# A change to a kernel

A Trainium2 kernel in raw Bass. Each change is traced through the code before it is run; then its result is given, and at the end why.

## The inputs

From the reference program:

~~~python
kernel_name = 'mk_decoder_postln_d2_seqx_r8_bf7d46'
~~~

The reference program's inputs, by name, type and shape:

~~~text
x: float32 [32, 128, 128]
ctx_1024: float32 [32, 128, 128]
fside_BxSx4_0: float32 [32, 128, 4]
L0_attn_Wq: float32 [128, 128]
L0_attn_bq: float32 [128]
L0_attn_Wk: float32 [32, 128]
L0_attn_bk: float32 [32]
L0_attn_Wv: float32 [32, 128]
L0_attn_bv: float32 [32]
L0_attn_Wo: float32 [128, 128]
L0_attn_bo: float32 [128]
L0_xattn_Wq: float32 [128, 1024]
L0_xattn_Wk: float32 [128, 1024]
L0_xattn_Wv: float32 [128, 1024]
L0_xattn_Wo: float32 [1024, 128]
L0_ffn_switch_w: float32 [128, 8]
L0_ffn_switch_b: float32 [8]
L0_ffn_w1: float32 [8, 128, 512]
L0_ffn_b1: float32 [8, 512]
L0_ffn_w2: float32 [8, 512, 128]
L0_ffn_b2: float32 [8, 128]
L1_attn_w_qkv: float32 [3072, 128]
L1_attn_w_out: float32 [128, 1024]
L1_attn_b_out: float32 [128]
L1_xattn_Wq: float32 [1024, 128]
L1_xattn_bq: float32 [1024]
L1_xattn_Wk: float32 [1024, 128]
L1_xattn_bk: float32 [1024]
L1_xattn_Wv: float32 [1024, 128]
L1_xattn_bv: float32 [1024]
L1_xattn_Wo: float32 [128, 1024]
L1_xattn_bo: float32 [128]
L1_xattn_Wg: float32 [16, 8]
L1_xattn_bg: float32 [16]
L1_ffn_router_w: float32 [128, 8]
L1_ffn_router_b: float32 [8]
L1_ffn_w1: float32 [8, 128, 512]
L1_ffn_b1: float32 [8, 512]
L1_ffn_w2: float32 [8, 512, 128]
L1_ffn_b2: float32 [8, 128]
~~~

## The kernel

This version passes the check below. Parts that the changes do not touch are left out, as marked.

~~~python
from contextlib import ExitStack
import numpy as np
import concourse.bass as bass
from concourse import mybir
F32 = mybir.dt.float32
BF16 = mybir.dt.bfloat16
ALU = mybir.AluOpType
ACT = mybir.ActivationFunctionType
AX = mybir.AxisListType
NB = 32
S = 128
D = 128
# ... lines 13 to 18 left out
TB = 512
NT = NB * S // TB
TT = TB // S
EPS = 1e-5
CLIP = 1e-6
NEG = -1e30
# ... lines 25 to 30 stand in the diff
        self.stack = stack
        self.dram = dram
        self.sems = []
        self.started = nc.alloc_semaphore("started")
        self.x_all = self.sb("x_all", [128, NB * D])
        self.xT_all = self.sb("xT_all", [128, NB * S])
# ... lines 37 to 41 left out
        self.half = self.sb("half", [128, 1])
        self.dve_mark = self.sb("dve_mark", [128, 1])
    def sb(self, name, shape, dt=F32, stack=None):
        return (stack or self.stack).enter_context(self.nc.sbuf_tensor(name, shape, dt))
    def ps(self, name, stack, shape=(128, 512), dt=F32):
        return stack.enter_context(self.nc.psum_tensor(name, list(shape), dt))
    def sem(self, name):
        handle = self.nc.alloc_semaphore(name)
        self.sems.append(handle)
        return handle
# ... lines 52 to 58 left out
def loads(n, b, par):
    return 8 * n * (b - par + 2)
def in_pairs(eng, batch, drain):
# ... lines 62 to 70 left out
def first_apart(eng, n, step):
    step(0)
    with eng.Fori(1, n) as i:
        step(i)
def broadcast_rows(ap, n):
    return bass.AP(tensor=ap.tensor, offset=ap.offset, ap=[[0, n]] + [list(p) for p in ap.ap])
def setup_phase(core):
    nc = core.nc
    s_consts = core.sem("consts_loaded")
    with nc.Block() as block:
        @block.sync
        def _(sp):
            sp.dma_start(core.ident[:, :], core.dram["identity"]).then_inc(s_consts, 16)
            sp.wait_ge(s_consts, 16)
        @block.gpsimd
        def _(pool):
            pool.memset(core.half_power[:, :], -0.5)
            pool.memset(core.zeros[:, :], 0.0)
            pool.memset(core.half[:, :], 0.5)
            pool.memset(core.eps_tile[:, :], EPS).then_inc(core.started, 1)
            pool.wait_ge(core.started, 1)
# ... lines 92 to 225 stand in the diff
        self.name = name
        self.bias = bias
        self.router = router
        self.res = core.sb(name + "_res", [128, D], stack=st)
        self.stats = core.sb(name + "_stats", [128, 6], stack=st)
        self.mv = core.sb(name + "_mv", [128, 2], stack=st)
        self.vpe = core.sb(name + "_vpe", [128, 1], stack=st)
        self.rstd = core.sb(name + "_rstd", [128, 1], stack=st)
        self.xn = core.sb(name + "_xn", [128, 2, D], stack=st)
        self.xs = core.sb(name + "_xTs", [128, S], stack=st)
# ... lines 236 to 246 left out
    def residual(self, v, b, y, x_in):
        k = 3 + (self.bias is not None)
        v.wait_ge(self.out_ready, b + 1)
        v.tensor_tensor(self.res[:, :], y, x_in, ALU.add).then_inc(self.res_step, 1)
        v.wait_ge(self.res_step, k * b + 1)
        if self.bias is not None:
            v.tensor_tensor(self.res[:, :], self.res[:, :], self.bias, ALU.add).then_inc(self.res_step, 1)
# ... lines 254 to 265 left out
    def normalise(self, v, b, par):
        v.wait_ge(self.rstd_ready, b + 1)
        v.tensor_scalar(self.xn[:, par, :], self.res[:, :], self.mv[:, 0:1], self.rstd[:, 0:1],
                        ALU.subtract, ALU.mult).then_inc(self.xn_ready, 1)
    def keep(self, pool, b, par):
        pool.wait_ge(self.xn_ready, b + 1)
        pool.tensor_copy(self.core.x_all[:, bass.ts(b, D)], self.xn[:, par, :]).then_inc(self.xn_kept, 1)
# ... lines 273 to 277 left out
    def move_xT(self, act, b, bank):
        act.wait_ge(self.x_turned, b + 1)
        act.wait_ge(self.xT_kept, b + 1)
        act.activation(self.xs[:, :], bank[:, 0:S], ACT.Copy).then_inc(self.x_moved, 1)
    def keep_T(self, pool, b):
        pool.wait_ge(self.x_moved, b + 1)
        pool.tensor_copy(self.core.xT_all[:, bass.ts(b, S)], self.xs[:, :]).then_inc(self.xT_kept, 1)
# ... lines 285 to 290 left out
    def move_logits(self, v, b):
# ... lines 292 to 294 left out
        v.tensor_tensor(self.core.logits_all[:, bass.ts(b, E)], self.bank[:, S:S + E], self.router[1],
                        ALU.add).then_inc(self.logits_moved, 1)
# ... lines 297 to 300 left out
def attention_phase(core, name, kind, hd, scale, out_bias, router, weights, emb=None):
    nc, dram = core.nc, core.dram
# ... lines 303 to 308 left out
    st = ExitStack()
    def head(g, i):
        return (HC * i + g) if rope else (8 * (g // 2) + 2 * i + g % 2)
    with st:
        sb = lambda n, shape, dt=F32: core.sb(f"{name}_{n}", shape, dt, stack=st)
        sem = lambda n: core.sem(f"{name}_{n}")
# ... lines 315 to 331 left out
        bias = sb("out_bias", [128, D]) if out_bias else None
        rw = sb("router_w", [128, E]) if router else None
        rb = sb("router_b", [128, E]) if router else None
        if rope:
# ... lines 336 to 344 left out
            src = sb("xT_in", [128, 2, S])
        else:
# ... lines 347 to 349 left out
            src = sb("cT_in", [128, 2, S])
        if boxes:
# ... lines 352 to 361 left out
            feats = sb("feats", [128, 2, 8, S])
            s_bg = sem("box_bias_step")
            s_feats = [sem(f"feats_loaded{k}") for k in range(2)]
# ... lines 365 to 390 left out
        if rope:
            wl += [(wqkv[:, :], dram["a0_wqkv"]), (bqkv[:, :], broadcast_rows(dram["a0_bqkv"], 128)),
                   (cos[:, :], dram["rope_cos"]), (sin[:, :], dram["rope_sin"]),
                   (wo[:, 0, :], dram["a0_wo"]),
                   (bias[:, :], broadcast_rows(dram["a0_bo"], 128))]
        else:
            wl += [(wq[:, :], dram[weights + "_wq"]), (wk[:, :], dram[weights + "_wk"]),
                   (wv[:, :], dram[weights + "_wv"]),
                   (wo[:, :, :], dram[weights + "_wo"].rearrange("(c p) n -> p c n", p=128))]
        if boxes:
            wl += [(bq[:, :], dram["x1_bq"]), (bk[:, :], dram["x1_bk"]), (bv[:, :], dram["x1_bv"]),
                   (bias[:, :], broadcast_rows(dram["x1_bo"], 128)),
                   (wbox[:, :, :].rearrange("p h j -> p (h j)"), dram["x1_wbox_sel"]),
                   (bg_row[:, :], broadcast_rows(dram["x1_bg"], 1))]
        if router:
            wl += [(rw[:, :], dram[router + "_w"]), (rb[:, :], broadcast_rows(dram[router + "_b"], 128))]
        n_w = len(wl)
        HALVES = 1 if rope else 2
        FILLS = [2, 1] if rope else [3, 3]
        with nc.Block() as block:
            @block.sync
# ... lines 412 to 418 stand in the diff
                        sp.dma_start(src[:, par, :], dram["xT"][bass.ds(b, 1), :, :]
                                     .rearrange("a p n -> p (a n)")).then_inc(s_src[par], 16)
                    else:
# ... lines 422 to 438 stand in the diff
                    if isinstance(b, int) and FILLS[k] * b + n == 0:
                        return
                    pe.wait_ge(s_mov[k], FILLS[k] * b + n)
                def project(b, par, part):
                    if rope:
                        if part == 0:
                            pe.wait_ge(s_src[par], loads(1, b, par))
                            fill(0, b, 0)
                            pe.matmul(bank_j[0][:, 0:192], src[:, par, :], wqkv[:, :], start=True, stop=True)\
# ... lines 448 to 463 left out
                    if part == 0:
                        pe.wait_ge(s_src[par], loads(1, b, par))
                    if part == 3:
                        return
                    for k in range(2):
# ... lines 469 to 476 left out
                        else:
                            mm = pe.matmul(bank_j[k][:, :], src[:, par, :], wv[:, k * 512:(k + 1) * 512],
                                           start=True, stop=True)
                        mm.then_inc(s_prj[k], 1)
                def scores(b, par, g, first):
# ... lines 482 to 485 left out
                        pe.wait_ge(s_shift, t - 1)
                    for i in range(HG):
                        h = head(g, i)
                        c, r = h // HC, 128 // HC * (h % HC)
                        mm = pe.matmul(bank_s[g % 2][:, i * S:(i + 1) * S], qT[r:r + hd, par, c, :],
                                       kT[r:r + hd, par, c, :], start=True, stop=True)
# ... lines 492 to 498 stand in the diff
                            for part in range(3):
                                pe.matmul(bank_g[:, i * S:(i + 1) * S], one_row[:, :],
                                          bg_wide[:, part, head(g, i), :], start=(i == 0 and part == 0),
                                          stop=False, skip_group_check=True)
                        for J in range(8):
                            out = bank_g[:, :].rearrange("p (h j) -> p h j", h=HG)[:, :, 16 * J:16 * J + 16]
                            h0 = head(g, 0)
                            mm = pe.matmul(out, feats[:, par, J, :], wbox[:, h0:h0 + 7:2, :],
                                           start=False, stop=(J == 7), skip_group_check=True)
                        mm.then_inc(s_box, 1)
                def turn_probs(b, g):
                    t = G * b + g
                    pe.wait_ge(s_gated if boxes else s_exp, t + 1)
                    if not (isinstance(t, int) and t == 0):
# ... lines 513 to 530 left out
                def turn_context(b, par, half, back):
# ... lines 532 to 534 left out
                    else:
                        pe.wait_ge(s_norm, G * b + 2 * half + 2)
# ... lines 537 to 604 left out
            def _(v):
# ... lines 606 to 611 left out
                if boxes:
                    v.tensor_copy(bv_wide[:, :, :], bv[:, :].rearrange("p (c a) -> p c a", a=1)
                                  .broadcast_to([128, CH, 128])).then_inc(s_bias, 1)
                    v.wait_ge(s_bias, 2)
                    v.tensor_tensor(bias[:, :], bias[:, :], bank_t[:, 0:D], ALU.add).then_inc(s_bias, 1)
# ... lines 617 to 627 left out
                    v.tensor_copy(bg_wide[:, :, :, :],
                                  bg_part[:, :, :].rearrange("p a (h n) -> p a h n", n=1)
                                  .broadcast_to([1, 3, H, S])).then_inc(s_bg, 1)
                def rotate(b, par):
                    R = 6
                    v.wait_ge(s_prj[0], 2 * b + 1)
                    v.tensor_tensor(z[:, :], bank_j[0][:, 0:192], bqkv[:, :], ALU.add).then_inc(s_mov[0], 1)
# ... lines 635 to 646 left out
                    def four(t3):
                        return t3[:, 16:20, :].rearrange("p (k a) d -> p k a d", a=1)\
                            .broadcast_to([128, 4, 4, 8])
                    v.tensor_tensor(kpad[:, :, :, 0:8], four(zc3), four(zs3), ALU.add).then_inc(s_pad, 1)
# ... lines 651 to 674 left out
                def gate(b, g):
# ... lines 676 to 679 left out
                    v.scalar_tensor_tensor(out=p, in0=bank_g[:, :], scalar=CLIP, in1=p,
                                           op0=ALU.max, op1=ALU.mult).then_inc(s_gated, 1)
                def shift(b, g, first):
# ... lines 683 to 689 left out
                    v.tensor_tensor(shifted[:, g % 2, :, :], sc,
                                    top[:, g % 2, :].rearrange("p (h a) -> p h a", a=1)
                                    .broadcast_to([128, HG, S]), ALU.subtract).then_inc(s_shift, 1)
                def scale_context(b, par, g):
# ... lines 694 to 699 left out
                    h0, step = (g, 4) if rope else (head(g, 0), 2)
                    v.tensor_tensor(ctx[:, par, h0:h0 + step * (HG - 1) + 1:step, :], o3[:, :, 0:hd],
                                    inv[:, :].rearrange("p (h a) -> p h a", a=1)
                                    .broadcast_to([128, HG, hd]), ALU.mult).then_inc(s_norm, 1)
# ... lines 704 to 741 left out
            def _(act):
                def empty(b, par, part):
                    if rope:
                        if part == 2:
                            act.wait_ge(s_prj[0], 2 * b + 2)
                            act.activation(kT[:, par, :, :].rearrange("p c n -> p (c n)"), bank_j[0][:, :],
                                           ACT.Copy).then_inc(s_mov[0], 1)
# ... lines 749 to 758 left out
                    if not boxes:
                        act.activation(dst[:, par, 0:4, :].rearrange("p c n -> p (c n)"), bank_j[0][:, :],
                                       ACT.Copy).then_inc(s_mov[0], 1)
                        return
                    for c in range(4):
                        ins = act.activation(dst[:, par, c, :], bank_j[0][:, c * S:(c + 1) * S], ACT.Identity,
                                             bias=(bq, bk)[part][:, c:c + 1])
                    ins.then_inc(s_mov[0], 1)
# ... lines 767 to 770 left out
                def exponentials(b, g, first):
# ... lines 772 to 775 left out
                    act.activation(probs[:, g % 2, :, :].rearrange("p h n -> p (h n)"),
                                   shifted[:, g % 2, :, :].rearrange("p h n -> p (h n)"), ACT.Exp,
                                   scale=scale).then_inc(s_exp, 1)
                def move_context(b, half):
                    act.wait_ge(s_cT, HALVES * b + half + 1)
                    n = CH // HALVES
                    act.activation(ctxT[:, n * half:n * half + n, :].rearrange("p c n -> p (c n)"),
                                   bank_t[:, 0:n * S], ACT.Copy).then_inc(s_cTm, 1)
# ... lines 784 to 810 left out
def pool_batches(pool, tail):
# ... lines 812 to 816 left out
    def pair(i):
# ... lines 818 to 820 left out
def expert_phase(core, name, top2, out):
    nc, dram = core.nc, core.dram
    st = ExitStack()
    with st:
        sb = lambda n, shape, dt=F32: core.sb(f"{name}_{n}", shape, dt, stack=st)
        sem = lambda n: core.sem(f"{name}_{n}")
# ... lines 827 to 858 left out
        s_a = sem("activated")
# ... lines 860 to 865 left out
        s_out = sem("stored")
        func = ACT.Relu if top2 else ACT.Gelu_apprx_tanh
        wp = "f1" if top2 else "f0"
        with nc.Block() as block:
            @block.sync
            def _(sp):
                sp.dma_start(b1[:, :, :].rearrange("p e c -> p (e c)"), dram[wp + "_b1"]).then_inc(s_w, 16)
                sp.dma_start(b2[:, :], dram[wp + "_b2"]).then_inc(s_w, 16)
                sp.dma_start(order[:, :], broadcast_rows(dram["order"], 128)).then_inc(s_w, 16)
                for e in range(E):
                    sp.dma_start(w1[:, e, :], dram[wp + "_w1"][e]).then_inc(s_w, 16)
                    sp.dma_start(w2[:, e, :, :], dram[wp + "_w2"][e].rearrange("(c p) n -> p c n", p=128))\
                        .then_inc(s_w, 16)
                if out is not None:
                    with sp.Fori(0, NT) as i:
                        sp.wait_ge(s_xn, i + 1)
                        sp.dma_start(out[bass.ts(i, TT), :, :].rearrange("b p n -> p b n"),
                                     core.x_all[:, bass.ts(i, TB)].rearrange("p (b n) -> p b n", b=TT))\
                            .then_inc(s_out, 16)
                    sp.wait_ge(s_out, 16 * NT)
            @block.tensor
            def _(pe):
                def values(i, e):
                    pe.wait_ge(s_a, FC * E * i + FC * (e + 1))
# ... lines 890 to 898 left out
                def tokens(i):
                    for e in range(E):
                        for c in range(FC):
                            if e > 0 or not isinstance(i, int):
                                pe.wait_ge(s_a, FC * E * i + FC * (e - 1) + c + 1)
                            pe.matmul(bank_h[c][:, :], w1[:, e, c * 128:(c + 1) * 128],
                                      core.xT_all[:, bass.ts(i, TB)], start=True, stop=True).then_inc(s_h, 1)
# ... lines 906 to 922 left out
            def _(act):
# ... lines 924 to 930 left out
                with act.Fori(0, NT) as i:
                    for e in range(E):
                        for c in range(FC):
                            act.wait_ge(s_h, FC * (E * i + e) + c + 1)
                            act.activation(hid[:, e % 2, c, :], bank_h[c][:, :], func,
                                           bias=b1[:, e, c:c + 1]).then_inc(s_a, 1)
            @block.vector
            def _(v):
                n = 0
                def did(ins):
                    nonlocal n
                    n += 1
                    ins.then_inc(s_gs, 1)
                    v.wait_ge(s_gs, n)
# ... lines 945 to 974 left out
                def tokens(i):
# ... lines 976 to 983 left out
                    v.tensor_tensor(acc[:, :, :].rearrange("p t d -> p (t d)"), bank_b[:, :],
                                    core.x_all[:, bass.ts(i, TB)], ALU.add).then_inc(s_ln, 1)
                    v.wait_ge(s_ln, 3 * i + 1)
                    for e in range(E):
# ... lines 988 to 990 left out
                        for t in range(TT):
                            ins = v.scalar_tensor_tensor(
                                out=acc[:, t, :], in0=bank_y[e % 2][:, t * D:(t + 1) * D],
                                scalar=gcur[:, t, e:e + 1], in1=acc[:, t, :], op0=ALU.mult, op1=ALU.add)
                        ins.then_inc(s_acc, 1)
                    v.wait_ge(s_acc, E * i + E)
                    for t in range(TT):
                        ins = v.bn_stats(stats[:, t, :], acc[:, t, :])
                    ins.then_inc(s_ln, 1)
                    core.wait_apart(v, s_ln, 3 * i + 2)
                    for t in range(TT):
                        ins = v.bn_aggr(mv[:, t, :], stats[:, t, :])
                    ins.then_inc(s_ln, 1)
                    v.wait_ge(s_rs, i + 1)
                    for t in range(TT):
                        ins = v.tensor_scalar(core.x_all[:, bass.ds(i * TB + t * D, D)], acc[:, t, :],
                                              mv[:, t, 0:1], rstd[:, t:t + 1], ALU.subtract, ALU.mult)
                    ins.then_inc(s_xn, 1)
                first_apart(v, NT, tokens)
            @block.gpsimd
            def _(pool):
                with pool.Fori(0, NT) as i:
                    pool.wait_ge(s_ln, 3 * i + 3)
                    pool.tensor_tensor(vpe[:, :], mv[:, :, 1], core.eps_tile[:, :], ALU.add).then_inc(s_eps, 1)
                    pool.wait_ge(s_eps, i + 1)
                    pool.tensor_tensor(rstd[:, :], vpe[:, :], core.half_power[:, :], ALU.pow).then_inc(s_rs, 1)
def block_attention_phase(core):
    nc, dram = core.nc, core.dram
# ... lines 1019 to 1024 left out
    st = ExitStack()
    with st:
        sb = lambda n, shape, dt=F32: core.sb(f"{name}_{n}", shape, dt, stack=st)
        sem = lambda n: core.sem(f"{name}_{n}")
# ... lines 1029 to 1037 left out
        bias = sb("bias", [128, D])
# ... lines 1039 to 1063 left out
        s_in = sem("x_in_turned")
# ... lines 1065 to 1096 left out
        with nc.Block() as block:
            @block.sync
            def _(sp):
                for t, source in wl:
                    sp.dma_start(t, source).then_inc(s_w, 16)
            @block.tensor
            def _(pe):
                def turn_in(b):
                    pe.wait_ge(s_xs, b + 1)
                    pe.transpose(bank_x[:, 0:S], xs[:, :], core.ident[:, :]).then_inc(s_in, 1)
# ... lines 1107 to 1148 left out
                def turn_context(b, par, half, wait):
                    pe.wait_ge(s_norm, G * b + 2 * half + 2)
                    if half == 0 and wait:
# ... lines 1152 to 1201 left out
            def _(act):
                def move_in(b):
                    act.wait_ge(s_in, b + 1)
                    act.activation(xe[:, QX:QX + S], bank_x[:, 0:S], ACT.Copy).then_inc(s_xe, 1)
                def exponentials(b, X):
                    act.wait_ge(s_shift, 2 * b + X + 1)
                    act.activation(probs[:, X, :, :].rearrange("p h n -> p (h n)"),
                                   shifted[:, X, :, :].rearrange("p h n -> p (h n)"), ACT.Exp,
                                   scale=float(HD) ** -0.5).then_inc(s_exp, 1)
                def empty(b, par, f):
                    act.wait_ge(s_prj[0], 5 * b + f // 2 + 1)
                    empty_bank(lambda o, i: act.activation(o, i, ACT.Copy), par, f).then_inc(s_mov[0], 1)
                def move_context(b, half):
                    act.wait_ge(s_cT, 2 * b + half + 1)
                    act.activation(ctxT[:, 4 * half:4 * half + 4, :].rearrange("p c n -> p (c n)"),
                                   bank_t[:, :], ACT.Copy).then_inc(s_cTm, 1)
# ... lines 1218 to 1243 left out
            def _(v):
                def shift(b, X):
# ... lines 1246 to 1248 left out
                    v.tensor_tensor(sc, bank_s[X][:, :].rearrange("p (l h n) -> p l h n", l=2, h=8),
                                    mask[:, :, :].rearrange("p l (h n) -> p l h n", h=1)
                                    .broadcast_to([128, 2, 8, 32]), ALU.add).then_inc(s_sh, 1)
# ... lines 1252 to 1254 left out
                    v.tensor_tensor(shifted[:, X, :, :], shifted[:, X, :, :],
                                    top[:, X, :].rearrange("p (h a) -> p h a", a=1)
                                    .broadcast_to([128, 16, 32]), ALU.subtract).then_inc(s_shift, 1)
                def spread(b, X):
# ... lines 1259 to 1261 left out
                    v.tensor_copy(fine[0:96, X, :, :].rearrange("p h (m a) -> p h m a", a=2),
                                  near.broadcast_to([96, 8, 16, 2])).then_inc(s_fine, 1)
# ... lines 1264 to 1269 left out
                    v.tensor_tensor(f4, f4, far.broadcast_to([96, 8, 8, 4]), ALU.add).then_inc(s_fine, 1)
# ... lines 1271 to 1275 left out
                def scale_context(b, par, g):
# ... lines 1277 to 1279 left out
                    v.tensor_tensor(sums[:, :, :], o3[:, :, HD:VW],
                                    level_w[:, :].rearrange("p (a q) -> p a q", a=1)
                                    .broadcast_to([128, HG, 4]), ALU.mult).then_inc(s_sum, 1)
                    v.wait_ge(s_sum, 4 * t + 1)
                    v.tensor_reduce(inv[:, :], sums[:, :, :], AX.X, ALU.add).then_inc(s_sum, 1)
                    v.wait_ge(s_sum, 4 * t + 2)
                    v.tensor_scalar(inv[:, :], inv[:, :], 1e-8, None, ALU.add).then_inc(s_sum, 1)
                    v.wait_ge(s_sum, 4 * t + 3)
                    v.reciprocal(inv[:, :], inv[:, :]).then_inc(s_sum, 1)
                    v.wait_ge(s_sum, 4 * t + 4)
                    h0 = heads(g)[0]
                    v.tensor_tensor(ctx[:, par, h0:h0 + 7:2, :], o3[:, :, 0:HD],
                                    inv[:, :].rearrange("p (h a) -> p h a", a=1)
                                    .broadcast_to([128, HG, HD]), ALU.mult).then_inc(s_norm, 1)
# ... lines 1294 to 1323 left out
                for par in range(2):
                    v.tensor_copy(val[:, par, :, HD:VW], quad[:, :].rearrange("p (a q) -> p a q", a=1)
                                  .broadcast_to([128, H, 4])).then_inc(s_set, 1)
# ... lines 1327 to 1332 left out
            def _(pool):
                def copy_in(b):
                    pool.tensor_copy(xs[:, :], core.x_all[:, bass.ts(b, D)]).then_inc(s_xs, 1)
                def half(n):
                    return core.half[:, :].broadcast_to([128, n])
                def pool_x(b):
                    x = xe[:, QX:QX + S]
                    pool.wait_ge(s_xe, b + 1)
                    pool.tensor_tensor(pairs[:, :], x[:, 0:S:2], x[:, 1:S:2], ALU.add).then_inc(s_pool, 1)
                    pool.wait_ge(s_pool, 4 * b + 1)
                    pool.tensor_tensor(pairs[:, :], pairs[:, :], half(64), ALU.mult).then_inc(s_pool, 1)
# ... lines 1344 to 1351 left out
                    for a, p0 in ((0, 16), (32, 48), (k0, 0), (k0 + 32, 0), (k0 + 64, 32)):
                        ins = pool.tensor_copy(xe[:, a:a + 16], pairs[:, p0:p0 + 16])
                    ins.then_inc(s_pool, 1)
# ... lines 1355 to 1361 left out
                def batch(b, par, back, more):
# ... lines 1363 to 1370 left out
                    if more and not (isinstance(b, int) and b == NB - 2):
                        pool.wait_ge(s_in, b + 2)
# ... lines 1373 to 1386 left out
def decoder_kernel(nc, dram, out, emb):
    stack = ExitStack()
    with stack:
        core = Core(nc, stack, dram)
# ... lines 1391 to 1402 left out
        attention_phase(core, "l1x", "boxes", 64, float(64) ** -0.5, True, "f1_router", "x1", emb)
        core.end_phase()
        expert_phase(core, "l1f", True, out)
def constants():
    f = np.float32
    c = {"identity": np.eye(128, dtype=f)}
    inv_freq = (f(1.0) / f(10000.0) ** (np.arange(0, 8, 2, dtype=f) / f(8))).astype(f)
    ang = (np.arange(S, dtype=f)[:, None] * inv_freq[None, :]).astype(f)
    cos, sin = np.cos(ang).astype(f), np.sin(ang).astype(f)
    c["rope_cos"] = np.concatenate([cos, cos], 1)
    c["rope_sin"] = np.concatenate([-sin, sin], 1)
    c["order"] = np.arange(E, 0, -1).astype(f)
    r = np.arange(32)
    near = (r[:, None] // 16 == r[None, :] // 16) & (r[None, :] <= r[:, None])
    far = r[:, None] // 16 == r[None, :] // 16
    m = np.where(np.concatenate([near, far], 1), 0.0, NEG).astype(f)
    c["level_mask"] = np.tile(m, (4, 1))
    q = np.arange(128) // 32
# ... lines 1421 to 1431 stand in the diff
    x, ctx, box = np.asarray(x), np.asarray(ctx_1024), np.asarray(fside_BxSx4_0)
# ... lines 1433 to 1442 stand in the diff
    c["a0_bo"] = a["L0_attn_bo"]
    for k in ("q", "k", "v", "o"):
        c["x0_w" + k] = a["L0_xattn_W" + k]
        c["x1_w" + k] = a["L1_xattn_W" + k].T
    qkv = a["L1_attn_w_qkv"]
    for i, k in enumerate("qkv"):
# ... lines 1449 to 1451 left out
    for k in ("q", "k", "v"):
        c["x1_b" + k] = a["L1_xattn_b" + k].reshape(8, 128).T
# ... lines 1454 to 1456 left out
    sel = np.zeros((8, 16, H, 16), np.float32)
    for j in range(16):
        sel[:, j, :, j] = wg.T
    c["x1_wbox_sel"] = sel.reshape(128, H * 16)
    for p, n in (("f0", "L0_ffn_"), ("f1", "L1_ffn_")):
# ... lines 1462 to 1464 left out
        c[p + "_b1"] = a[n + "b1"].reshape(E, FC, 128).transpose(2, 0, 1).reshape(128, E * FC)
    c.update(constants())
    return {k: np.ascontiguousarray(v) for k, v in c.items()}
def kernel(**inputs):
    import concourse.bacc as bacc
    from concourse.bass_utils import run_bass_kernel_spmd
    nc = bacc.Bacc("TRN2", target_bir_lowering=False, num_devices=1)
    arrays = {"in_" + k: v for k, v in host_arrays(**inputs).items()}
# ... lines 1473 to 1479 stand in the diff
~~~

## The check

Each version is built for the chip and then run in the instruction-level simulator with its race detector on. The run must end, and the outputs must be finite and agree with the reference within bounds. A version can fail by a data race, a semaphore race, a deadlock, NaN or inf, wrong values, a read of memory that it has not written, or a refusal by the build. The simulator fills memory that was never written with NaN and refuses most reads of bytes that still belong to an earlier tile. The race detector takes semaphore waits and drains, with what follows from them, as order. Queue order serves between TensorE's matmuls and transposes, except in the row-tile case below; on another engine it does not order a compute instruction's write after an earlier compute instruction's read, whatever the distance. It also counts as data races, when nothing orders them, two engines on one PSUM bank and 32-partition quadrant, reads included; two matmuls from different row tiles of one tiling mode into one bank and quadrant; and two Pool instructions in which different Q7 cores both read or both write the same 16 partitions, the cores being counted from each operand's start partition. A wait on an engine's compute instruction covers its earlier compute instructions. Most reads of SBUF or PSUM bytes last written under another tensor's name are refused, padding included.

## Change 1, to the kernel above

~~~diff
--- before.py
+++ after.py
@@ -25,6 +25,7 @@
 TWO_PI_HI = 6.28125
 TWO_PI_LO = 2 * np.pi - 6.28125
 MAGIC = 1.5 * 2.0 ** 23
+ANGLE_MAX = 3.1415925
 class Core:
     def __init__(self, nc, stack, dram):
         self.nc = nc
@@ -92,134 +93,156 @@
 def geometry_phase(core, emb):
     nc, dram = core.nc, core.dram
     NJ = 8
-    W = NJ * S
+    PB = NB // 2
+    NQ = PB // 2
+    W = 2 * NJ * S
+    K = 64
     st = ExitStack()
     with st:
-        lo = core.sb("box_lo", [128, NB * S], stack=st)
-        hi = core.sb("box_hi", [128, NB * S], stack=st)
-        size = core.sb("box_size", [128, NB * S], stack=st)
-        lo_j = core.sb("box_lo_j", [128, NB * NJ], stack=st)
-        hi_j = core.sb("box_hi_j", [128, NB * NJ], stack=st)
-        tmp_j = core.sb("tmp_j", [128, NB * NJ], stack=st)
-        con = core.sb("geo_consts", [128, 8], stack=st)
-        pair = core.sb("geo_pair", [128, 2, W], stack=st)
-        turns = core.sb("geo_turns", [128, 2, W], stack=st)
-        feat = core.sb("geo_feat", [128, 2, W], stack=st)
-        s_in = core.sem("boxes_loaded")
+        sb = lambda n, shape: core.sb("geo_" + n, shape, stack=st)
+        lo = sb("lo", [128, PB * S])
+        hi = sb("hi", [128, PB * S])
+        size = sb("size", [128, PB * S])
+        lo_j = sb("lo_j", [128, PB * NJ])
+        hi_j = sb("hi_j", [128, PB * NJ])
+        size_j = sb("size_j", [128, PB * NJ])
+        magic = sb("magic", [128, 2])
+        quarter = sb("quarter", [128, 1])
+        pos = sb("pos", [128, 2, W])
+        turns = sb("turns", [128, 2, W])
+        angle = sb("angle", [128, W])
+        feat = sb("feat", [128, 2, 2, W])
+        s_in = core.sem("geo_boxes_loaded")
         s_pre = core.sem("geo_prepared")
-        s_diff = core.sem("geo_diff")
-        s_ratio = core.sem("geo_ratio")
-        s_log = core.sem("geo_log")
-        s_v = core.sem("geo_step")
-        s_angle = core.sem("geo_angle")
-        s_feat = core.sem("geo_feature")
+        s_prelog = core.sem("geo_log_sizes")
+        s_d = core.sem("geo_distance_step")
+        s_dist = core.sem("geo_distance_ready")
+        s_a = core.sem("geo_log_step")
+        s_turns = core.sem("geo_turns_ready")
+        s_r = core.sem("geo_reduce_step")
+        s_angle = core.sem("geo_angle_ready")
+        s_abs = core.sem("geo_abs_ready")
+        s_feat = core.sem("geo_features_ready")
         s_out = [core.sem(f"geo_stored{k}") for k in range(2)]
-        LO_W, HI_W, OFF, IS_POS, IS_RATIO, FLOOR, PHASE, PHASE_TURNS = range(8)
-        def c(k):
-            return con[:, k:k + 1]
-        def grid(t, b):
-            return t[:, bass.ts(b, S)].rearrange("p (a n) -> p a n", a=1).broadcast_to([128, NJ, S])
-        def cols(t, b):
-            return t[:, bass.ts(b, NJ)].rearrange("p (n a) -> p n a", a=1).broadcast_to([128, NJ, S])
-        def tile(t, par):
-            return t[:, par, :].rearrange("p (n m) -> p n m", n=NJ)
+        def grid(t, q, rows):
+            return t[0:rows, bass.ts(q, 2 * S)].rearrange("p (c a n) -> p c a n", c=2, a=1)\
+                .broadcast_to([rows, 2, NJ, S])
+        def cols(t, q, rows):
+            return t[0:rows, bass.ts(q, 2 * NJ)].rearrange("p (c n a) -> p c n a", c=2, a=1)\
+                .broadcast_to([rows, 2, NJ, S])
+        def four(t, par, rows):
+            return t[0:rows, par, :].rearrange("p (c n m) -> p c n m", c=2, n=NJ)
+        def steps(eng, front, back):
+            front(0, 0)
+            front(1, 1)
+            back(0, 0)
+            with eng.Fori(1, NQ // 2) as i:
+                front(2 * i, 0)
+                back(2 * i - 1, 1)
+                front(2 * i + 1, 1)
+                back(2 * i, 0)
+            back(NQ - 1, 1)
         with nc.Block() as block:
             @block.sync
             def _(sp):
-                n = 0
-                for d in range(8):
-                    for t, side in ((lo, 0), (hi, 1)):
-                        src = dram["boxesT"][:, 2 * side + d % 2, :]
-                        sp.dma_start(t[16 * d:16 * d + 16, :].rearrange("p (b n) -> p b n", b=NB),
-                                     broadcast_rows(src, 16)).then_inc(s_in, 16)
+                for kind in range(2):
+                    for a in range(2):
+                        for co in range(2):
+                            p = 64 * kind + 32 * a + 16 * co
+                            for t, side in ((lo, 0), (hi, 1)):
+                                src = dram["boxesT"].rearrange("(i a) c n -> a c i n", a=2)[a, 2 * side + co]
+                                sp.dma_start(t[p:p + 16, :].rearrange("p (b n) -> p b n", b=PB),
+                                             broadcast_rows(src, 16)).then_inc(s_in, 16)
                 sp.dma_start(lo_j[:, :], dram["boxes_lo_j"]).then_inc(s_in, 16)
                 sp.dma_start(hi_j[:, :], dram["boxes_hi_j"]).then_inc(s_in, 16)
-                sp.dma_start(con[:, :], dram["geo_consts"]).then_inc(s_in, 16)
-                with sp.Fori(0, NB // 2) as i:
-                    for par in range(2):
-                        b = 2 * i + par
-                        sp.wait_ge(s_feat, b + 1)
-                        sp.dma_start(emb[bass.ds(b, 1), :, :].rearrange("a p n -> p (a n)"),
-                                     feat[:, par, :]).then_inc(s_out[par], 16)
+                def store(q, par):
+                    sp.wait_ge(s_feat, q + 1)
+                    for c in range(2):
+                        for trig in range(2):
+                            sp.dma_start(emb[bass.ds(2 * q + c, 1), trig, :, :].rearrange("a p n -> p (a n)"),
+                                         feat[:, par, trig, c * NJ * S:(c + 1) * NJ * S])\
+                                .then_inc(s_out[par], 16)
+                with sp.Fori(0, NQ // 2) as i:
+                    store(2 * i, 0)
+                    store(2 * i + 1, 1)
                 for par in range(2):
-                    sp.wait_ge(s_out[par], 8 * NB)
+                    sp.wait_ge(s_out[par], 32 * NQ)
             @block.vector
             def _(v):
-                v.wait_ge(s_in, 16 * 19)
-                k = 0
+                v.wait_ge(s_in, 16 * 18)
+                v.memset(magic[:, 0:1], MAGIC)
+                v.memset(magic[:, 1:2], -MAGIC)
+                v.memset(quarter[:, :], float(np.pi / 2))
+                n = 0
                 def did(ins):
-                    nonlocal k
-                    k += 1
+                    nonlocal n
+                    n += 1
                     ins.then_inc(s_pre, 1)
-                    v.wait_ge(s_pre, k)
+                    v.wait_ge(s_pre, n)
                 did(v.tensor_tensor(size[:, :], hi[:, :], lo[:, :], ALU.subtract))
+                did(v.tensor_tensor(size_j[:, :], hi_j[:, :], lo_j[:, :], ALU.subtract))
                 did(v.tensor_scalar(size[:, :], size[:, :], 1.0, None, ALU.add))
-                did(v.reciprocal(size[:, :], size[:, :]))
-                did(v.tensor_scalar(size[:, :], size[:, :], c(IS_POS), c(IS_RATIO), ALU.mult, ALU.add))
-                did(v.tensor_scalar(hi[:, :], hi[:, :], c(HI_W), None, ALU.mult))
-                did(v.scalar_tensor_tensor(out=lo[:, :], in0=lo[:, :], scalar=c(LO_W), in1=hi[:, :],
-                                           op0=ALU.mult, op1=ALU.add))
-                did(v.tensor_scalar(lo[:, :], lo[:, :], c(OFF), None, ALU.add))
-                did(v.tensor_scalar(hi_j[:, :], hi_j[:, :], c(HI_W), None, ALU.mult))
-                did(v.scalar_tensor_tensor(out=lo_j[:, :], in0=lo_j[:, :], scalar=c(LO_W), in1=hi_j[:, :],
-                                           op0=ALU.mult, op1=ALU.add))
-                did(v.tensor_scalar(lo_j[:, :], lo_j[:, :], c(OFF), None, ALU.add))
-                did(v.tensor_scalar(hi_j[:, :], lo_j[:, :], c(IS_RATIO), c(IS_POS), ALU.mult, ALU.add))
-                did(v.reciprocal(hi_j[:, :], hi_j[:, :]))
-                did(v.tensor_scalar(lo_j[:, :], lo_j[:, :], c(IS_POS), None, ALU.mult))
-                K = 8
-                def batches(i):
-                    for par in range(2):
-                        b = 2 * i + par
-                        t = tile(pair, par)
-                        n = b * K
-                        if not isinstance(i, int):
-                            v.wait_ge(s_feat, b - 1)
-                        def step(j, ins):
-                            ins.then_inc(s_v, 1)
-                            v.wait_ge(s_v, n + j)
-                        step(1, v.tensor_tensor(t, grid(lo, b), cols(hi_j, b), ALU.mult))
-                        step(2, v.tensor_tensor(t, t, cols(lo_j, b), ALU.subtract))
-                        step(3, v.tensor_tensor(t, t, grid(size, b), ALU.mult))
-                        step(4, v.scalar_tensor_tensor(out=pair[:, par, :], in0=pair[:, par, :],
-                                                       scalar=-1.0, in1=pair[:, par, :],
-                                                       op0=ALU.mult, op1=ALU.max))
-                        v.tensor_scalar(pair[:, par, :], pair[:, par, :], c(FLOOR), None, ALU.max)\
-                            .then_inc(s_ratio, 1)
-                        v.wait_ge(s_log, b + 1)
-                        step(5, v.tensor_scalar(turns[:, par, :], turns[:, par, :], MAGIC, MAGIC,
-                                                ALU.add, ALU.subtract))
-                        step(6, v.scalar_tensor_tensor(out=pair[:, par, :], in0=turns[:, par, :],
-                                                       scalar=-TWO_PI_HI, in1=pair[:, par, :],
-                                                       op0=ALU.mult, op1=ALU.add))
-                        step(7, v.scalar_tensor_tensor(out=pair[:, par, :], in0=turns[:, par, :],
-                                                       scalar=-TWO_PI_LO, in1=pair[:, par, :],
-                                                       op0=ALU.mult, op1=ALU.add))
-                        step(8, v.tensor_scalar(pair[:, par, :], pair[:, par, :], c(PHASE), 3.1415925,
-                                                ALU.add, ALU.min))
-                        v.tensor_scalar(pair[:, par, :], pair[:, par, :], -3.1415925, None, ALU.max)\
-                            .then_inc(s_angle, 1)
-                first_apart(v, NB // 2, batches)
+                did(v.tensor_scalar(size_j[:, :], size_j[:, :], 1.0, None, ALU.add))
+                did(v.tensor_tensor(lo[0:K, :], lo[0:K, :], hi[0:K, :], ALU.add))
+                did(v.tensor_tensor(lo_j[0:K, :], lo_j[0:K, :], hi_j[0:K, :], ALU.add))
+                did(v.tensor_scalar(lo[0:K, :], lo[0:K, :], 0.5, None, ALU.mult))
+                did(v.tensor_scalar(lo_j[0:K, :], lo_j[0:K, :], 0.5, None, ALU.mult))
+                did(v.reciprocal(size[0:K, :], size[0:K, :]))
+                v.wait_ge(s_prelog, 2)
+                def distance(q, par):
+                    if not (isinstance(q, int) and q < 2):
+                        v.wait_ge(s_angle, q - 1)
+                    v.tensor_tensor(four(pos, par, 128), grid(lo, q, 128), cols(lo_j, q, 128), ALU.subtract)\
+                        .then_inc(s_d, 1)
+                    v.wait_ge(s_d, 3 * q + 1)
+                    t = four(pos, par, K)
+                    v.tensor_tensor(t, t, grid(size, q, K), ALU.mult).then_inc(s_d, 1)
+                    v.wait_ge(s_d, 3 * q + 2)
+                    t = pos[0:K, par, :]
+                    v.scalar_tensor_tensor(out=t, in0=t, scalar=-1.0, in1=t, op0=ALU.mult, op1=ALU.max)\
+                        .then_inc(s_d, 1)
+                    v.wait_ge(s_d, 3 * q + 3)
+                    v.tensor_scalar(t, t, 0.001, None, ALU.max).then_inc(s_dist, 1)
+                def reduce(q, par):
+                    v.wait_ge(s_turns, q + 1)
+                    t, m = pos[:, par, :], turns[:, par, :]
+                    v.scalar_tensor_tensor(out=t, in0=m, scalar=-TWO_PI_HI, in1=t, op0=ALU.mult, op1=ALU.add)\
+                        .then_inc(s_r, 1)
+                    v.wait_ge(s_r, 2 * q + 1)
+                    v.scalar_tensor_tensor(out=t, in0=m, scalar=-TWO_PI_LO, in1=t, op0=ALU.mult, op1=ALU.add)\
+                        .then_inc(s_r, 1)
+                    v.wait_ge(s_r, 2 * q + 2)
+                    if not (isinstance(q, int) and q == 0):
+                        v.wait_ge(s_feat, q)
+                    v.tensor_scalar(angle[:, :], t, ANGLE_MAX, -ANGLE_MAX, ALU.min, ALU.max)\
+                        .then_inc(s_angle, 1)
+                steps(v, distance, reduce)
             @block.scalar
             def _(act):
-                def batches(i):
-                    for par in range(2):
-                        b = 2 * i + par
-                        act.wait_ge(s_ratio, b + 1)
-                        act.activation(pair[:, par, :], pair[:, par, :], ACT.Ln).then_inc(s_diff, 1)
-                        act.wait_ge(s_diff, 2 * b + 1)
-                        act.activation(pair[:, par, :], pair[:, par, :], ACT.Copy, scale=100.0)\
-                            .then_inc(s_diff, 1)
-                        act.wait_ge(s_diff, 2 * b + 2)
-                        act.activation(turns[:, par, :], pair[:, par, :], ACT.Identity,
-                                       bias=c(PHASE_TURNS), scale=float(1 / (2 * np.pi))).then_inc(s_log, 1)
-                    for par in range(2):
-                        b = 2 * i + par
-                        act.wait_ge(s_angle, b + 1)
-                        if not isinstance(i, int):
-                            act.wait_ge(s_out[par], 16 * i)
-                        act.activation(feat[:, par, :], pair[:, par, :], ACT.Sin).then_inc(s_feat, 1)
-                first_apart(act, NB // 2, batches)
+                act.wait_ge(s_pre, 4)
+                act.activation(lo[K:128, :], size[K:128, :], ACT.Ln).then_inc(s_prelog, 1)
+                act.activation(lo_j[K:128, :], size_j[K:128, :], ACT.Ln).then_inc(s_prelog, 1)
+                def logs(q, par):
+                    act.wait_ge(s_dist, q + 1)
+                    act.activation(pos[0:K, par, :], pos[0:K, par, :], ACT.Ln).then_inc(s_a, 1)
+                    act.wait_ge(s_a, 3 * q + 1)
+                    act.activation(pos[:, par, :], pos[:, par, :], ACT.Copy, scale=100.0).then_inc(s_a, 1)
+                    act.wait_ge(s_a, 3 * q + 2)
+                    act.activation(turns[:, par, :], pos[:, par, :], ACT.Identity, bias=magic[:, 0:1],
+                                   scale=float(1 / (2 * np.pi))).then_inc(s_a, 1)
+                    act.wait_ge(s_a, 3 * q + 3)
+                    act.activation(turns[:, par, :], turns[:, par, :], ACT.Identity, bias=magic[:, 1:2])\
+                        .then_inc(s_turns, 1)
+                def waves(q, par):
+                    act.wait_ge(s_angle, q + 1)
+                    if not (isinstance(q, int) and q < 2):
+                        act.wait_ge(s_out[par], 32 * (q - par))
+                    act.activation(feat[:, par, 0, :], angle[:, :], ACT.Sin)
+                    act.activation(angle[:, :], angle[:, :], ACT.Abs).then_inc(s_abs, 1)
+                    act.wait_ge(s_abs, q + 1)
+                    act.activation(feat[:, par, 1, :], angle[:, :], ACT.Sin, bias=quarter[:, 0:1],
+                                   scale=-1.0).then_inc(s_feat, 1)
+                steps(act, logs, waves)
 class Tail:
     def __init__(self, core, st, name, bias, router=None):
         self.core = core
@@ -412,7 +435,8 @@
             def _(sp):
                 for t, source in wl:
                     sp.dma_start(t, source).then_inc(s_w, 16)
-                def load(b, par, wait):
+                def load(half, par, wait):
+                    b = 2 * half + par
                     if wait:
                         sp.wait_ge(s_box if boxes else s_prj[1], (G if boxes else FILLS[1]) * (b - 1))
                     if rope:
@@ -422,17 +446,20 @@
                         sp.dma_start(src[:, par, :], dram["ctxT"][bass.ds(b, 1), :, :]
                                      .rearrange("a p n -> p (a n)")).then_inc(s_src[par], 16)
                     if boxes:
-                        sp.dma_start(feats[:, par, :, :].rearrange("p a n -> p (a n)"),
-                                     emb[bass.ds(b, 1), :, :].rearrange("a p n -> p (a n)"))\
-                            .then_inc(s_feats[par], 16)
+                        for trig in range(2):
+                            for kind in range(2):
+                                p, r = 64 * trig + 32 * kind, 64 * kind + 32 * par
+                                sp.dma_start(feats[p:p + 32, par, :, :].rearrange("p a n -> p (a n)"),
+                                             emb[bass.ds(half, 1), trig, r:r + 32, :]
+                                             .rearrange("a p n -> p (a n)")).then_inc(s_feats[par], 16)
                 load(0, 0, False)
-                load(1, 1, False)
+                load(0, 1, False)
                 if rope:
                     sp.dma_start(core.x_all[:, :].rearrange("p (b n) -> p b n", b=NB),
                                  dram["x"].rearrange("b p n -> p b n")).then_inc(s_x, 16)
                 with sp.Fori(1, NB // 2) as i:
-                    load(2 * i, 0, True)
-                    load(2 * i + 1, 1, True)
+                    load(i, 0, True)
+                    load(i, 1, True)
             @block.tensor
             def _(pe):
                 def fill(k, b, n):
@@ -492,7 +519,7 @@
                     mm.then_inc(s_scores, 1)
                     if boxes:
                         if g == 0:
-                            pe.wait_ge(s_feats[par], loads(1, b, par))
+                            pe.wait_ge(s_feats[par], loads(4, b, par))
                         if not (first and g == 0):
                             pe.wait_ge(s_gated, t)
                         for i in range(HG):
@@ -1421,11 +1448,6 @@
     c["quadrant"] = (q[:, None] == np.arange(4)[None, :]).astype(f)
     lw = np.array([[1, 0, 0, 0], [.5, 1, 0, 0], [.25, .25, 1, 0], [.25, .25, .5, 1]], dtype=f)
     c["level_weight"] = lw[q]
-    d = np.arange(128) // 16
-    pos = (d % 4) < 2
-    c["geo_consts"] = np.stack([np.where(pos, 0.5, -1.0), np.where(pos, 0.5, 1.0), np.where(pos, 0.0, 1.0),
-                                pos, ~pos, np.where(pos, 0.001, 1e-30), np.where(d >= 4, np.pi / 2, 0.0),
-                                np.where(d >= 4, 0.25, 0.0)], 1).astype(f)
     return c
 def host_arrays(x, ctx_1024, fside_BxSx4_0, **w):
     a = {k: np.asarray(v) for k, v in w.items()}
@@ -1433,10 +1455,10 @@
     c = {"x": x, "xT": x.transpose(0, 2, 1), "ctxT": ctx.transpose(0, 2, 1)}
     boxT = box.transpose(0, 2, 1)
     c["boxesT"] = boxT
-    pick = np.arange(8) % 2
     for side, key in ((0, "boxes_lo_j"), (1, "boxes_hi_j")):
-        t = boxT[:, 2 * side + pick, :].reshape(NB, 8, 8, 16)
-        c[key] = t.transpose(1, 3, 0, 2).reshape(128, NB * 8)
+        t = boxT[:, 2 * side:2 * side + 2, :].reshape(NB // 2, 2, 2, 8, 16)
+        t = t.transpose(1, 2, 4, 0, 3).reshape(64, NB // 2 * 8)
+        c[key] = np.concatenate([t, t], 0)
     c["a0_wqkv"] = np.concatenate([a["L0_attn_Wq"].T, a["L0_attn_Wk"].T, a["L0_attn_Wv"].T], 1)
     c["a0_bqkv"] = np.concatenate([a["L0_attn_bq"], a["L0_attn_bk"], a["L0_attn_bv"]])
     c["a0_wo"] = a["L0_attn_Wo"].T
@@ -1473,7 +1495,7 @@
     dram = {k[3:]: nc.dram_tensor(k, v.shape, mybir.dt.from_np(v.dtype), kind="ExternalInput").ap()
             for k, v in arrays.items()}
     out = nc.dram_tensor("out_x", (NB, S, D), F32, kind="ExternalOutput").ap()
-    emb = nc.dram_tensor("box_features", (NB, 128, 8 * S), F32, kind="Internal").ap()
+    emb = nc.dram_tensor("box_features", (NB // 2, 2, 128, 8 * S), F32, kind="Internal").ap()
     decoder_kernel(nc, dram, out, emb)
     r = run_bass_kernel_spmd(nc, [arrays], core_ids=[0])
     return r.results[0]["out_x"]
~~~

### Trace

1. Inventory of the diff.
- `ANGLE_MAX`: a new Python constant.
- `geometry_phase`: now works on pairs of batches. PB=16, NQ=8, W=2048, K=64. New `lo/hi/size`, `*_j`, `magic`, `quarter`, `pos`, `turns`, a single `angle`, and `feat[128,2,2,W]`. Semaphores `s_in`, `s_pre`, `s_prelog`, `s_d`, `s_dist`, `s_a`, `s_turns`, `s_r`, `s_angle`, `s_abs`, `s_feat`, `s_out`.
- `attention_phase` loads: `load(half, par, wait)`, with four DMAs into `feats` per batch.
- `scores`: the wait becomes `loads(4, b, par)`.
- Host: `geo_consts` dropped, `boxes_*_j` reordered, `emb` shape (16, 2, 128, 1024).

2. Space and input loads. `lo`, `hi` and `size` take 8 KiB each; `pos` 16, `turns` 16, `angle` 8, `feat` 32. That is about 98 KiB with the small ones, and `x_all` plus `xT_all` add 32 KiB, well under about 208. `s_in` receives 2·2·2·2 = 16 DMAs plus 2, and `v.wait_ge(s_in, 16 * 18)` is the full total. The p values 64·kind+32·a+16·co cover all 128 partitions. The host array is [64,128] doubled to [128,128], matching `lo_j` with PB·NJ = 128. `geo_consts` has no printed reader left.

3. Preparation. `did` waits after every instruction. ScalarE waits `s_pre` at 4, when both sizes have had 1.0 added and the subtractions have finished reading `lo` and `lo_j`. ScalarE then writes `lo[64:128]` and `lo_j[64:128]`, while VectorE touches only `[0:64]` of them and takes the reciprocal of `size[0:64]`. The partitions are disjoint. `v.wait_ge(s_prelog, 2)` stands before the first distance. The memsets of `magic` and `quarter` precede `s_dist`, on which ScalarE waits, so they are covered and written. Start partitions are 0 or 64, and VectorE's two-input operands start together.

4. Could the pipeline deadlock? VectorE runs distance 0, distance 1, reduce 0, distance 2, reduce 1, distance 3, reduce 2 and so on to reduce 7. ScalarE runs logs 0, logs 1, waves 0, logs 2, waves 1, and so on. Reduce 0 needs `s_turns` 1 from logs 0. Distance 2 needs `s_angle` 1 from reduce 0. Reduce 1 needs `s_feat` 1 from waves 0, which needs `s_angle` 1. At i=2: distance 4 needs `s_angle` 3, which reduce 2 has given; reduce 3 needs `s_feat` 3, which waves 2 gives before logs 4. Last, reduce 7 needs `s_feat` 7 from waves 6. No cycle.

5. Counts. `s_d` rises three times per q, and the waits are 3q+1 to 3q+3. `s_a` rises three times, and its waits agree. `s_r` rises twice. `s_out[par]` rises 64 per store; waves 2 waits 64, waves 3 waits 32·(3−1)=64, waves 6 waits 192. The end value 32·8=256 equals four stores. Store q+2 on that semaphore cannot start before waves q+2 signals `s_feat`, so increments do not mix.

6. Reuse of `pos` and `turns`. Distance 2 overwrites `pos[:,0,:]`. Its earlier reader, the clamp of reduce 0, is awaited by `s_angle` ≥ 1, and ScalarE's reads of it lie behind `s_turns`. Logs 2 writes `turns[:,0,:]` after `s_dist` 3, which follows that same `s_angle` wait. Both are ordered across the engines.

7. Reuse of the single `angle`. Reduce q writes it after `v.wait_ge(s_feat, q)`, so both sines of waves q−1 are done. Within waves, ScalarE issues:
`act.activation(feat[:, par, 0, :], angle[:, :], ACT.Sin)`
`act.activation(angle[:, :], angle[:, :], ACT.Abs).then_inc(s_abs, 1)`
What separates the first instruction's read of all 2048 columns from the second's write over the same columns? The Sin has no `then_inc`, and no wait stands between them. `act.wait_ge(s_abs, q + 1)` comes only after the Abs, so it orders the second Sin's read behind the write, not the write behind the first read.

8. Could another wait close that pair? For q=0, `act.wait_ge(s_angle, 1)` precedes both. For q=2, the `s_out[0]` wait also precedes both. Only queue order remains. The Trainium skill's PSUM page says the ScalarE queue is strict FIFO, but that is issue order. The check states that on an engine other than TensorE queue order does not order a write after an earlier read, whatever the distance. The pair is therefore unordered on every q from 0 to 7, over the whole [128, 2048] range.

9. Other ScalarE neighbours. In `logs` each in-place step follows a wait on its predecessor: `s_a` 3q+1, 3q+2, 3q+3. The Sin into `feat[:, par, 0, :]` has no increment of its own, but the later `s_feat` covers it for the store. The stall-free pair in step 7 is the exception.

10. Values. For kind 0: |c_i−c_j|/size_i, floor 0.001, Ln, times 100. For kind 1: Ln(size_i)−Ln(size_j), times 100, the log of the same ratio for positive sizes. Adding and subtracting MAGIC in two fp32 activations rounds to whole turns. Sin(π/2−|a|) is cos(a), as the old phase gave. The clamp holds inputs within ±3.1415925.

11. Feature store and load. `emb[2q+c]` holds row 64·kind+32·a+16·co+j. The load takes `r = 64*kind+32*par` to `p = 64*trig+32*kind`, giving row group trig·4+kind·2+co, the old order of d. Four DMAs give 64 per batch; `loads(4,0,0)` = 64, and `loads(4,2,0)` = 128. `load(i, par)` still gives b = 2i+par. `emb` indices reach 15 of 16. The `end_phase` body is left out, so ordering across phases is not traced.

12. Weighing. Space, counts, shapes, progress and values show no failure. The one finding is the write-after-read on `angle` between the first Sin and Abs on ScalarE. It is present on every schedule and first met in waves(0,0), before any later phase. The forecast is a data race reported there.

Verdict before the run: it fails with a data race (chance of passing: 6 in 100).

### Result

The version passed the check.

## Why change 1 passed

A near version failed with a data race:

~~~text
RaceCondition: Single-core race (core 0)
WRITE(geo_pos) without proper synchronization with prior op READ(geo_pos) which is DVE instruction #3882, but this WRITE is only synchronized with DVE instructions through #3881.
Prior Instruction I-6942 : DVE TensorScalarPtr wait:S[geo_reduce_step]>=2 out=[dt.float32@geo_angle_set:[[2048, 128], [1, 2048]]] in=[dt.float32@geo_pos_set:[[4096, 128], [1, 2048]], 3.1415925, -3.1415925] op0=AluOpType.min reverse0=False op1=AluOpType.max reverse1=False apply_transpose=False is_tensor_scalar_addr=False is_scalar_tensor_tensor=False is_tensor_tensor_scan=False negate_second_output=False  update:S[geo_angle_ready]++1
[cut]
~~~

From that version to this one:

~~~diff
--- before.py
+++ after.py
@@ -191,4 +191,6 @@
                 v.wait_ge(s_prelog, 2)
                 def distance(q, par):
+                    if not (isinstance(q, int) and q < 2):
+                        v.wait_ge(s_angle, q - 1)
                     v.tensor_tensor(four(pos, par, 128), grid(lo, q, 128), cols(lo_j, q, 128), ALU.subtract)\
                         .then_inc(s_d, 1)
~~~

The change's pipeline reuses `pos[:, par, :]` two steps later. VectorE ends `reduce(0, 0)` with the clamp that reads `t` into `angle`, then goes straight to `distance(2, 0)`, which writes `four(pos, par, 128)`. `v.wait_ge(s_angle, q - 1)` asks for 1, the increment carried by that clamp, so the read is finished.

The near version lacks those two lines. Its message shows a clamp waiting on `geo_reduce_step` at 2, which fits q=0, as DVE #3882. The write is synchronized only through #3881, likely the second `scalar_tensor_tensor`, covered by that wait. The write is likely `distance(2, 0)`; the message cuts it off. The deciding rule, from the check's text and this message, is that VectorE queue order does not order a write after a read.

Sin followed by Abs on `angle` has no such wait, yet passed. Unlike the first instruction of `distance`, which writes `pos` without reading it, Abs also reads every element it writes. Likely the detector takes that own read as the engine's latest and drops Sin's; no printed message confirms this. On the chip the skill calls ScalarE strict FIFO; the pair was not run there.

The trace in hindsight. What went wrong for this check is the forecast drawn in step 12 from step 8's conclusion: "The pair is therefore unordered on every q from 0 to 7". Steps 7 and 8 found correctly that no wait separates Sin from Abs, but step 8 assumed that a plain write and an in-place rewrite are judged alike. The printed `act.activation(angle[:, :], angle[:, :], ACT.Abs)` shows the difference: its input is exactly its output, over the same range that Sin reads. By the check's wording alone, the pair still looks like a race, so the code could suggest this exception but the wording did not prove it. Step 12 built near-certainty on it. Step 6 had already closed the real risk, `pos` reused by `distance`, with the right wait. The counts in steps 4 and 5 recount correctly.

To carry over. When a software pipeline reuses a buffer on one VectorE queue, find the wait that covers its last reader before the new write. Treat a write-only overwrite and an in-place operation on the range just read as different cases, and hold less confidence in the second.
